# A change to a kernel

A Trainium2 kernel in raw Bass. Each change is traced through the code before it is run; then its result is given, and at the end why.

## The inputs

From the reference program:

~~~python
kernel_name = 'mk_gnn_resnorm_d4_gnn_r64_0a89d3'
~~~

The reference program's inputs, by name, type and shape:

~~~text
x: float32 [100000, 48]
src: int32 [25000]
dst: int32 [25000]
edge_attr_40: float32 [25000, 40]
edge_attr_48: float32 [25000, 48]
edge_weight: float32 [25000]
node_type_119: int32 [100000]
node_vec: float32 [100000]
L0_gnn_eps: float32 [1]
L1_gnn_W: float32 [48, 48]
L1_gnn_b: float32 [48]
L2_gnn_W: float32 [48, 48]
L2_gnn_b: float32 [48]
L3_gnn_W1: float32 [48, 40]
L3_gnn_b1: float32 [48]
L3_gnn_W2: float32 [48, 48]
L3_gnn_b2: float32 [48]
L3_gnn_emb: float32 [119, 32]
L3_gnn_adaptW: float32 [32, 32]
L3_gnn_gamma: float32 [48]
L3_gnn_beta: float32 [48]
~~~

## The kernel

This version passes the check below. Parts that the changes do not touch are left out, as marked.

~~~python
from contextlib import ExitStack, contextmanager
import concourse.bass as bass
from concourse import mybir
P = 128
D = 48
N = 100000
CN = 784
NP = P * CN
E = 25000
CE = 196
EP = P * CE
R = 28
H = 14
NBLK = CE // R
# ... lines 15 to 22 left out
Z = 120
# ... lines 24 to 43 left out
    def __init__(self, sem, step=1):
        self.sem, self.step, self.n, self.turn = sem, step, 0, 0
    def add(self):
        self.n += self.step
        return self.step
    def up(self, times=1):
        self.n += self.step * times
        return self.now()
# ... lines 52 to 66 left out
        before = {c: c.n for c in per}
# ... lines 68 to 75 left out
def bass_gnn(nc, A, OUT):
    ALU, ACT, X = mybir.AluOpType, mybir.ActivationFunctionType, mybir.AxisListType.X
    ctx = ExitStack()
    with ctx:
# ... lines 80 to 101 left out
        MG = sb("MG", [P, 1 + CE, D])
        M = MG[:, 1:1 + CE, :]
        XD = sb("XD", [P, CE, XW])
        XS = XD[:, :, 0:D]
# ... lines 106 to 110 left out
        du = sb("du", [P, 2, R, D])
        sq = sb("sq", [P, 2, R, D])
# ... lines 113 to 115 left out
        hT = sb("hT", [98, 2, 512])
        w1c = sb("w1c", [98, 96])
        mu = sb("mu", [P, 2, R])
        var = sb("var", [P, 2, R])
        std = sb("std", [P, 2, R])
# ... lines 121 to 128 left out
        pre = sb("pre", [P, CE])
# ... lines 130 to 145 left out
        w1b = sb("w1b", [97, 96])
        w2b = sb("w2b", [97, 96])
# ... lines 148 to 153 left out
        rows = sb("rows", [P, 3, D])
# ... lines 155 to 160 left out
        rbc = sb("rbc", [P, D])
# ... lines 162 to 166 left out
        su = sub[:, :, :].rearrange("p h w -> p (h w)")[:, 0:R * D].rearrange("p (c d) -> p c d", d=D)
# ... lines 168 to 202 left out
        ring4 = ring[:, :, :, :].rearrange("p h c w -> p (h c w)")[:, 0:4 * H * D].rearrange(
# ... lines 204 to 206 left out
        PS = ctx.enter_context(nc.psum_tensor("PS", [P, 8 * 512], F32))
        psT0, psT1, psA, psB, psC, psO0, psG, psS = (PS[:, k * 512:(k + 1) * 512] for k in range(8))
        psT = [psT0, psT1]
        psO = [psO0, psA, psB, psC, psS]
        muP = psG[:, 384:384 + 2 * R].rearrange("p (h c) -> p h c", h=2)
        srsP = psG[:, 440:440 + 2 * R].rearrange("p (h c) -> p h c", h=2)
        t0P = psS[:, 0:CE]
# ... lines 214 to 219 left out
        ROWS = tuple(f"rows{c}" for c in range(CE // H))
        S = {n: sem(n) for n in (
            "dve", "act", "pool",
            "look", "flag", "g_ld", "g_ask", "g_turned", "g_dve", "g_pool", "g_sorted", "g_places", "g_fill",
            "g_rows", "g_trans", "g_copied", "g_ea", "g_st", "g_free",
            "consts", "edges", "ea48", "init", "spread", "returned", "pool_turns", "pe_turns",
            "hot", "lane_ready", "lane_hot", "counted", "deg_done", "col_ready", "xa_ld0", "xa_ld1", "xa_done",
# ... lines 227 to 245 left out
        def _(sp):
# ... lines 247 to 259 left out
            for at, of in ((0, 0), (D + 1, D)):
                sp.dma_start(w1c[at:at + D, :], A["w1b"][of:of + D, :]).then_inc(consts.sem, consts.add())
            sp.dma_start(w1c[2 * D + 1:2 * D + 2, :], A["w1b"][2 * D:2 * D + 1, :]).then_inc(consts.sem, consts.add())
            for j, name in enumerate(("b2", "gamma", "beta")):
                sp.dma_start(rows[:, j, :], A[name].broadcast_to([P, D])).then_inc(consts.sem, consts.add())
            sp.dma_start(c2e[:, :], A["eps"].broadcast_to([P, 1])).then_inc(consts.sem, consts.add())
# ... lines 266 to 293 left out
            def load_edges(src, dst, weight, ea):
# ... lines 295 to 299 left out
                sp.dma_start(M, ea.rearrange("(p c) d -> p c d", p=P)).then_inc(ea48.sem, ea48.add())
# ... lines 301 to 402 left out
        def _(pool):
# ... lines 404 to 417 left out
            rows, xs_free = views(*ROWS), views("xs_free")[0]
            def gather_in_place(table, w, of, free=None):
                for c in range(CE // H):
                    if free:
                        pool.wait_ge(free.sem, free.up())
                    for t in range(c * H, c * H + H):
                        pool.indirect_dma_start(
                            XD[:, t, 0:w], None, table, bass.IndirectOffsetOnAxis(ap=of[:, t:t + 1], axis=0)
                                ).then_inc(rows[c].sem, rows[c].add())
# ... lines 427 to 432 left out
            def ring_used(h):
                pool.wait_ge(ring_read.sem, ring_read.up())
# ... lines 435 to 450 left out
            def scatter(table, rows_of=stage, halved=False):
                for c in range(CE // H):
                    h = c % 2
                    pool.wait_ge(rows_ready.sem, rows_ready.up())
                    for t in range(H):
                        if halved and c == 0 and t == H // 2:
                            pool.wait_ge(rows_ready.sem, rows_ready.up())
                        pool.indirect_dma_start(
                            table, bass.IndirectOffsetOnAxis(ap=put[:, c * H + t:c * H + t + 1], axis=0),
# ... lines 460 to 464 left out
            def sort_edges():
                g_own, g_fill, g_free = views("g_pool", "g_fill", "g_free")
                pool.wait_ge(S["g_places"], 1)
                with loop(pool, CE // H, {g_own: 1, g_fill: H, g_free: 1}) as c:
                    nc.gpsimd.tensor_copy(idx[:, 0, :], srcI[:, bass.ds(c * H, H)]).then_inc(g_own.sem, g_own.add())
                    pool.wait_ge(g_own.sem, g_own.now())
                    pool.sem_inc(S["pool_turns"], 1)
                    for t in range(H):
                        pool.indirect_dma_start(
                            ring[:, 0, t, 0:EW], None, A["erec"],
                            bass.IndirectOffsetOnAxis(ap=idx[:, 0, t:t + 1], axis=0)).then_inc(g_fill.sem, g_fill.add())
# ... lines 476 to 491 left out
            ring_read.n = CE // H
            pool.wait_ge(short_done.sem, short_done.up())
            scatter(X2)
            for h in range(2):
                pool.wait_ge(rec_st[h].sem, rec_st[h].up(NBLK))
# ... lines 497 to 500 left out
            pool.wait_ge(S["h2_st"], 16 * NBLK)
# ... lines 502 to 506 left out
        def _(act):
# ... lines 508 to 510 left out
            centered, var_ready, rows_new, scanned = views("centered", "var_ready", "rows_new", "scanned")
# ... lines 512 to 520 left out
            def before(c, h, to=maskT):
                nc.scalar.activation(terms[:, h, :, 0:1],
                                     MG[:, bass.ds(c * H, 1), :].rearrange("p c d -> p d c"), ACT.Copy
                                     ).then_inc(spread.sem, spread.add())
                nc.scalar.activation(to[:, :, 1:H + 1],
                                     cont[:, bass.ds(c * H, H)].unsqueeze(1).broadcast_to([P, D, H]),
                                     ACT.Copy).then_inc(spread.sem, spread.add())
            def give_back(c, h):
                act.wait_ge(scanned.sem, scanned.up())
                nc.scalar.activation(M[:, bass.ds(c * H, H), :],
                                     sums[:, h, :, 1:H + 1].rearrange("p d c -> p c d"), ACT.Copy
                                     ).then_inc(returned.sem, returned.add())
                act.wait_ge(returned.sem, returned.now())
            def squares(units):
                for h, u in units:
                    act.wait_ge(centered.sem, centered.up())
                    nc.scalar.activation(sq[:, h, :, :], u, ACT.Square).then_inc(S["squared"], 1)
            def roots(units, scale=1.0 / D):
                for h, u in units:
                    act.wait_ge(var_ready.sem, var_ready.up())
                    nc.scalar.activation(std[:, h, :], var[:, h, :], ACT.Sqrt, bias=lneps[:, 0:1],
                                         scale=scale).then_inc(S["std_ready"], 1)
            def norm(units, scale=1.0 / D):
                squares(units)
                roots(units, scale)
            def evacuate(groups=range(4), tall=96):
                for g in groups:
                    w = 256 if g == 3 else 512
                    act.wait_ge(trans.sem, trans.up())
                    nc.scalar.activation(hT[0:tall, g % 2, 0:w], psT[g % 2][0:tall, 0:w], ACT.Copy
                                         ).then_inc(S["hT_ready"], 1)
            def to_stage(of, i, halves=(0, 1)):
                if 0 in halves:
                    act.wait_ge(rows_new.sem, rows_new.up())
                for h in halves:
                    stage_free(h)
                    nc.scalar.activation(stage[:, h, :, :], of[:, bass.ds((2 * i + h) * H, H), :], ACT.Copy
# ... lines 558 to 561 left out
            pair = [(0, du[:, 0, :, :]), (1, du[:, 1, :, :])]
            xld = views("xa_ld0", "xa_ld1")
            def degrees(k):
                for h in range(2):
                    act.wait_ge(xld[h].sem, xld[h].up())
                    rows_of, cols = din[:, h, :].rearrange("p (c w) -> p c w", w=XW), bass.ds((k + h) * R, R)
                    nc.scalar.activation(rows_of[:, :, D + 2], cum[:, cols], ACT.Copy).then_inc(own.sem, own.add())
                    nc.scalar.activation(rows_of[:, :, D + 3], deg[:, cols], ACT.Copy).then_inc(own.sem, own.add())
# ... lines 570 to 590 left out
            for _ in range(DBLK // 2):
                norm(pair, c2s[:, 0:1])
            def to_stage1(c):
                if c % 2 == 0:
                    act.wait_ge(rows_new.sem, rows_new.up())
                h, cols = c % 2, bass.ds(c * H, H)
                stage_free(h)
                nc.scalar.activation(stage1[:, h, :, 0:D], XS[:, cols, :], ACT.Copy).then_inc(own.sem, own.add())
                nc.scalar.activation(stage1[:, h, :, D], XD[:, cols, D + 3], ACT.Copy).then_inc(own.sem, own.add())
                act.wait_ge(own.sem, own.now())
                act.sem_inc(S["rows_ready"], 1)
            for i in range(0, NBLK, 2):
                norm([(0, su[:, :, :])] + pair[1:] if i + 1 < NBLK else [(0, su[:, :, :])])
# ... lines 604 to 606 left out
            def short1(n):
# ... lines 608 to 610 left out
                evacuate(tall=97)
# ... lines 612 to 619 left out
            evacuate(tall=97)
# ... lines 621 to 644 left out
            def update():
                evacuate()
                norm(pair[:1])
            evacuate()
            for h, (a, b) in enumerate(FIRST):
                act.wait_ge(centered.sem, centered.up())
                nc.scalar.activation(sq[:, 0, a:b, :], du[:, 0, a:b, :], ACT.Square).then_inc(S["squared"], 1)
                act.wait_ge(var_ready.sem, var_ready.up())
                nc.scalar.activation(std[:, 0, a:b], var[:, 0, a:b], ACT.Sqrt, bias=lneps[:, 0:1], scale=1.0 / D
                                     ).then_inc(S["std_ready"], 1)
                act.wait_ge(rows_new.sem, rows_new.up())
                stage_free(h)
                nc.scalar.activation(stage[:, h, :, :], XS[:, h * H:(h + 1) * H, :], ACT.Copy).then_inc(S["rows_ready"], 1)
            for i in range(1, 4):
                update()
                to_stage(XS, i)
            update()
            update()
            to_stage(XS, 4)
            update()
            to_stage(XS, 5)
            to_stage(XS, 6, (0,))
# ... lines 667 to 669 left out
            for c in range(CE // H):
                h, cols = c % 2, slice(c * H, (c + 1) * H)
# ... lines 672 to 675 left out
                nc.scalar.activation(ring[:, h, :, D:RW], GX[:, cols, :], ACT.Copy).then_inc(own.sem, own.add())
                nc.scalar.activation(ring[:, h, :, 0:D], M[:, cols, :], ACT.Copy).then_inc(own.sem, own.add())
                act.wait_ge(own.sem, own.now())
                act.dma_start(recv[:, cols, :], ring[:, h, :, :]).then_inc(rec_st[h].sem, rec_st[h].add())
            to_stage(XS, 6, (1,))
            fill[0].n = fill[1].n = CE // 2 * 16
            rb_ld, h2_ready = views("rb_ld0", "rb_ld1"), views("h2_ready")[0]
            rb_st, (ring_read, h2_st) = views("rb_st0", "rb_st1"), views("ring_read", "h2_st")
            by_src = RECB.rearrange("(p c) w -> p c w", p=P)
            def dense_pair():
                squares(pair)
                for h in range(2):
                    act.wait_ge(var_ready.sem, var_ready.up())
                    nc.scalar.activation(std[:, h, :], var[:, h, :], ACT.Sqrt, bias=lneps[:, 0:1], scale=1.0 / D
                                         ).then_inc(own.sem, own.add())
                    nc.scalar.activation(std2[:, h, :], var[:, h, :], ACT.Sqrt, bias=eps2[:, 0:1],
                                         scale=(1.0 + EPS) / D).then_inc(own.sem, own.add())
                    act.wait_ge(own.sem, own.now())
                    act.sem_inc(S["std_ready"], 1)
                norm(pair)
            def records(c, h):
                cols = bass.ds(c * H, H)
                act.wait_ge(fill[h].sem, fill[h].up(H))
                act.dma_start(by_src[:, cols, :], ring[:, h, :, :]).then_inc(rb_st[h].sem, rb_st[h].add())
                nc.scalar.activation(nv[:, cols], ring[:, h, :, 2 * D], ACT.Copy).then_inc(own.sem, own.add())
                nc.scalar.activation(put4[:, cols], ring[:, h, :, PLACE], ACT.Copy).then_inc(own.sem, own.add())
                act.wait_ge(own.sem, own.now())
                act.sem_inc(S["ring_free"], 1)
                before(c, h)
                give_back(c, h)
            record_turn = {own: 4, scanned: 2, spread: 4, returned: 2, fill[0]: H, fill[1]: H, rb_st[0]: 1, rb_st[1]: 1}
            act.wait_ge(S["by_src"], 1)
            for i in range(REC_PAIRS):
                for h in range(2):
                    records(2 * i + h, h)
                dense_pair()
            for i in range(NBLK - REC_PAIRS):
                for h in range(2):
# ... lines 714 to 720 stand in the diff
                act.dma_start(back[:, h, :, :], by_src[:, bass.ds(c * H, H), :]).then_inc(rb_ld[h].sem, rb_ld[h].add())
            h2_rows = H2.rearrange("(p c) d -> p c d", p=P)
            for h in range(2):
                act.wait_ge(rb_st[h].sem, rb_st[h].now())
                load_back(h, h)
            for h in range(4):
                refill(h)
                act.sem_inc(S["h2_free"], 1)
            for i in range(NBLK):
                evacuate()
                cols = bass.ds(i * R, R)
                act.wait_ge(h2_ready.sem, h2_ready.up())
                act.dma_start(h2_rows[:, cols, :], M[:, cols, :]).then_inc(h2_st.sem, h2_st.add())
            for i in range(NBLK):
                norm(pair[:1])
                if i in SRC_PAIRS:
                    dense_pair()
            act.wait_ge(h2_st.sem, h2_st.now())
# ... lines 739 to 749 stand in the diff
                                     scale=1.0 / D).then_inc(S["std_ready"], 1)
                give_back(c, h)
                if not last:
                    load_back(c + 2, h)
            term_turn = {own: 2, scanned: 2, spread: 4, returned: 2, centered: 2, var_ready: 2, ring_read: 2,
                         rb_ld[0]: 1, rb_ld[1]: 1}
            for i in range(LAST_PAIRS):
                for h in range(2):
                    terms_of(2 * i + h, h)
                dense_pair()
            for i in range(NBLK - 1 - LAST_PAIRS):
# ... lines 761 to 764 left out
            for at, n in PIECES:
                for _ in range(2):
                    act.wait_ge(centered.sem, centered.up())
                    nc.scalar.activation(sq[:, 0, 0:n, :], halfP[:, 0:n, :], ACT.Square).then_inc(S["squared"], 1)
                    act.wait_ge(var_ready.sem, var_ready.up())
                    nc.scalar.activation(std[:, 0, 0:n], var[:, 0, 0:n], ACT.Sqrt, bias=lneps[:, 0:1], scale=1.0 / D
                                         ).then_inc(S["std_ready"], 1)
# ... lines 772 to 775 left out
                nc.scalar.activation(stage[:, h, off:off + n, :], XS[:, at:at + n, :], ACT.Copy
                                     ).then_inc(S["rows_ready"], 1)
        @block.tensor
        def _(pe):
            T = nc.tensor
            hot, ask, h_ready, hT_ready, mm_used = views("hot", "ask_pe", "h_ready", "hT_ready", "mm_used")
            ld = views("ld0", "ld1")
            pe.wait_ge(S["consts"], 16 * 25)
            pe.wait_ge(S["init"], 1)
            def flip():
                pe.wait_ge(ask.sem, ask.up())
                T.transpose(psG[0:D + 1, 0:P], tail[:, :], ident[:, :]).then_inc(S["pe_done"], 1)
            def flip_back(at):
                pe.wait_ge(ask.sem, ask.up())
                T.transpose(psG[:, P:P + D + 1], shT[:, at:at + P], ident[0:D + 1, 0:D + 1]).then_inc(S["pe_done"], 1)
            def product(blocks, weights, w=D, parts=False):
                tall = D + w
                def turn(k):
                    rows_of, h = blocks[k // 4]
# ... lines 795 to 800 stand in the diff
                    last.then_inc(S["trans"], 1)
                turn(0)
                turn(1)
                for k in range(4 * len(blocks)):
                    g = k % 4
                    pe.wait_ge(hT_ready.sem, hT_ready.up())
                    used = mm_used.up()
                    if k < 2:
                        pe.wait_ge(mm_used.sem, used)
                    elif k >= 5:
                        pe.wait_ge(mm_used.sem, used - 3)
                    for j in range(2 if g == 3 else 4):
                        last = T.matmul(psO[k % 5][:, j * 96:(j + 1) * 96], hT[0:tall + 1, g % 2, j * P:(j + 1) * P],
                                        weights[:, :], start=True, stop=True)
                    last.then_inc(S["mm"], 1)
                    if k + 2 < 4 * len(blocks):
                        if parts and k == 0:
                            pe.wait_ge(h_ready.sem, h_ready.up())
                        turn(k + 2)
            def sort_edges():
                g_ask, g_rows, g_copied = views("g_ask", "g_rows", "g_copied")
                for n in sort_turns()[0]:
                    pe.wait_ge(g_ask.sem, g_ask.up())
                    for h in range(2):
                        last = T.transpose(psT[0][:, h * P:(h + 1) * P], (vb, va)[n][:, h * P:(h + 1) * P], ident[:, :])
                    last.then_inc(S["g_turned"], 1)
                with loop(pe, CE // H, {g_rows: 1, g_copied: H}) as c:
                    pe.wait_ge(g_rows.sem, g_rows.up())
                    pe.sem_inc(S["pe_turns"], 1)
                    for t in range(H):
                        pe.wait_ge(g_copied.sem, g_copied.up())
                        pe.sem_inc(S["pe_turns"], 1)
                        T.transpose(psT[0][0:A_DIM, 0:P], ring[:, 0, t, D:D + A_DIM], ident[:, :]
# ... lines 834 to 839 left out
            T.matmul(psG[0:G, 0:Z], adT, embT, start=True, stop=True).then_inc(S["pe_done"], 1)
            pe.wait_ge(ask.sem, ask.up())
            T.matmul(psG[0:Z, 0:Z], embT, aez, start=True, stop=True).then_inc(S["pe_done"], 1)
# ... lines 843 to 846 left out
            def count_edges(g, start, stop):
# ... lines 848 to 850 left out
                for c in range(2):
                    last = T.matmul((psA, psB)[c][:, 0:CN // 2], ohp[:, lane_hot.n % 2, g, :],
                                    ohc[:, g, c * (CN // 2):(c + 1) * (CN // 2)],
                                    start=start, stop=stop, skip_group_check=True)
                last.then_inc(S["counted"], 1)
# ... lines 856 to 864 left out
            for n in sort_turns()[0]:
                pe.wait_ge(ask.sem, ask.up())
                for h in range(2):
                    last = T.transpose(psT[0][:, h * P:(h + 1) * P], (vb, va)[n][:, h * P:(h + 1) * P], ident[:, :])
                last.then_inc(S["pe_done"], 1)
            pe.wait_ge(ask.sem, ask.up())
            for a in range(2):
                last = T.transpose(psT[0][0:CE // 2, a * P:(a + 1) * P], zs[:, a * (CE // 2):(a + 1) * (CE // 2)], ident[:, :])
            last.then_inc(S["pe_done"], 1)
# ... lines 874 to 877 left out
            for i in range(NBLK):
                for _ in range(PER // 2):
                    product([(din[:, h, :], h) for h in range(2)], w1c, YW)
            hots, ma, mused = views("hots", "mlp_a", "mlp_used")
            mld = views("mlp_ld0", "mlp_ld1", "mlp_ld2")
            def hidden(k):
                pe.wait_ge(mld[k % 3].sem, mld[k % 3].up(2))
                pe.sem_inc(S["pe_turns"], 1)
                T.matmul(psA[0:2 * D, :], wm1[:, :], eaT[k % 3], start=True, stop=True).then_inc(S["mlp_t"], 1)
            def factors(k):
# ... lines 888 to 890 left out
                for c in range(min(8, CE - 8 * k)):
                    bank = ((psB, psC), (psO[0], psS))[k % 2][c // 4]
                    last = T.matmul(bank[:, c % 4 * Z:(c % 4 + 1) * Z], zT[:, k % 2, c * P:(c + 1) * P], logit[:, :],
                                    start=True, stop=True)
                last.then_inc(S["mlp_o"], 1)
                pe.wait_ge(ma.sem, ma.up())
                for j in range(4):
                    last = T.matmul((psG, psT[1])[k % 2][:, j * 2 * D:(j + 1) * 2 * D],
                                    h1T[:, k % 2, j * P:(j + 1) * P], wm2[:, :], start=True, stop=True)
                last.then_inc(S["mlp_g"], 1)
                if k + 1 < GROUPS:
                    hidden(k + 1)
            hidden(0)
            for k in range(GROUPS):
                factors(k)
# ... lines 906 to 922 stand in the diff
            flip_back(0)
        @block.vector
        def _(dve):
            V = nc.vector
            own, = views("dve")
            def one(instruction):
                instruction.then_inc(own.sem, own.add())
                dve.wait_ge(own.sem, own.now())
            def along(t, w=D):
                return t.unsqueeze(2).broadcast_to([P, t.shape[1], w])
            def down(t, n=R):
                return t.unsqueeze(1).broadcast_to([P, n, t.shape[1]])
            act_done, pe_done = views("act_done", "pe_done")
            ld, st, rows_in = views("ld0", "ld1"), views("st0", "st1"), views(*ROWS)
            squared, std_ready, mm, counted = views("squared", "std_ready", "mm", "counted")
            mm_used, spread, returned, scanned = views("mm_used", "spread", "returned", "scanned")
# ... lines 939 to 945 left out
            V.memset(hT[:, :, :], 1.0).then_inc(own.sem, own.add())
# ... lines 947 to 958 left out
            one(V.tensor_reduce(zcol[:, :], t1[:, 0:Z], X, ALU.add))
            one(V.tensor_scalar(rows[:, 0, :], rows[:, 0, :], 0.0, None, ALU.max))
            one(V.tensor_reduce(mu[:, 0, 0:1], rows[:, 0, :], X, ALU.add))
            one(V.scalar_tensor_tensor(rbc[:, :], mu[:, 0, 0:1].broadcast_to([P, D]), -1.0 / D, rows[:, 0, :],
                                       ALU.mult, ALU.add))
            dve.sem_inc(S["init"], 1)
            dve.sem_inc(mm_used.sem, mm_used.up(2))
# ... lines 966 to 970 left out
            one(V.tensor_reduce(carry[:, 0:1], end[:, :], X, ALU.add))
            one(V.tensor_copy(tail[:, :], carry[:, 0:1].broadcast_to([P, D + 1])))
            ask_pe()
            one(V.tensor_reduce(carry[0:1, 1:2], psG[0:1, 0:P], X, ALU.add))
# ... lines 975 to 977 left out
            def sort(own, ask, answered, pos):
                def one(instruction):
                    instruction.then_inc(own.sem, own.add())
                    dve.wait_ge(own.sem, own.now())
# ... lines 982 to 1015 left out
                for m in range(1, 16):
# ... lines 1017 to 1030 left out
                    elif m == 8:
# ... lines 1032 to 1074 left out
            def flipped(to, column):
                one(V.tensor_copy(tail[:, :], column.broadcast_to([P, D + 1])))
                ask_pe()
                one(V.tensor_copy(to[:, :], psG[0:D + 1, 0:P]))
            def order(key, after, before):
# ... lines 1080 to 1083 left out
                one(V.tensor_scalar(pre[:, :], key, key[:, 0:1], cont[:, 0:1], ALU.is_equal, ALU.mult))
                one(V.tensor_scalar(suf[:, :], key, key[:, CE - 1:CE], carry[:, 0:1], ALU.is_equal, ALU.mult))
                flipped(fullT, pre[:, CE - 1:CE])
# ... lines 1087 to 1112 left out
            for i in range(CE // R):
                for t in range(R):
                    g = t % 4
                    dve.wait_ge(counted.sem, counted.up())
                    V.tensor_scalar(ohc[:, g, :], iota[:, :], colf[:, bass.ds(i * R + t, 1)], None, ALU.is_equal
# ... lines 1118 to 1123 left out
            one(V.tensor_copy(tail[:, :], cum[:, CN - 1:CN].broadcast_to([P, D + 1])))
# ... lines 1125 to 1135 left out
            one(V.reciprocal(deg, deg))
# ... lines 1137 to 1141 left out
            def scan(h, by):
                part = slice(h * D * (H + 1), (h + 1) * D * (H + 1))
                return V.tensor_tensor_scan(sums_row[:, part], by[:, :, :].rearrange("p d c -> p (d c)"),
                                            terms_row[:, part], 0.0, ALU.mult, ALU.add)
            def summed(h, parts=3, by=maskT):
                dve.wait_ge(spread.sem, spread.up(parts))
# ... lines 1148 to 1159 left out
            for i in range(2 * NBLK):
                dve.wait_ge(rows_in[i].sem, rows_in[i].up(H))
                cols = bass.ds(i * H, H)
                V.tensor_tensor(terms[:, 0, :, 1:H + 1].rearrange("p d c -> p c d"), M[:, cols, :], XS[:, cols, :],
                                ALU.add
                                ).then_inc(own.sem, own.add())
                V.tensor_copy(maskC[:, :, 1:H + 1], cont[:, cols].unsqueeze(1).broadcast_to([P, D, H])
                              ).then_inc(own.sem, own.add())
                V.tensor_copy(zs[:, cols], XD[:, cols, D + 1].bitcast(I32)).then_inc(own.sem, own.add())
                one(V.tensor_copy(terms[:, 0, :, 0:1], MG[:, bass.ds(i * H, 1), :].rearrange("p c d -> p d c")))
# ... lines 1170 to 1172 left out
                one(V.tensor_copy(M[:, cols, :], sums[:, 0, :, 1:H + 1].rearrange("p d c -> p c d")))
# ... lines 1174 to 1182 left out
            def carries(with_counts, last=M[:, CE - 1, :]):
# ... lines 1184 to 1186 left out
                V.tensor_copy(tail[:, 0:D], last).then_inc(own.sem, own.add())
# ... lines 1188 to 1196 left out
            def carried(cols, mask=pre, n=R, work=su):
                one(V.tensor_tensor(work[:, :, :], along(mask[:, cols]), down(shift), ALU.mult))
                one(V.tensor_tensor(M[:, cols, :], M[:, cols, :], work[:, :, :], ALU.add))
            mean, inverse, shift = muP, srsP, carryP
            def norm(units, factor=None, free=False, stores=False, keep=None):
                for h, x, u, out in units:
                    V.tensor_reduce(mean[:, h, :], x, X, ALU.add).then_inc(own.sem, own.add())
                dve.wait_ge(own.sem, own.now())
                for h, x, u, out in units:
                    V.scalar_tensor_tensor(u, along(mean[:, h, :]), -1.0 / D, x, ALU.mult, ALU.add
                                           ).then_inc(S["centered"], 1)
                for h, x, u, out in units:
                    dve.wait_ge(squared.sem, squared.up())
                    if free:
                        dve.sem_inc(S["in_free"], 1)
                    V.tensor_reduce(var[:, h, :], sq[:, h, :, :], X, ALU.add).then_inc(S["var_ready"], 1)
                for h, x, u, out in units:
                    dve.wait_ge(std_ready.sem, std_ready.up())
                    V.reciprocal(inverse[:, h, :], std[:, h, :]).then_inc(own.sem, own.add())
                    if keep:
                        V.tensor_copy(keep(h), var[:, h, :]).then_inc(own.sem, own.add())
                dve.wait_ge(own.sem, own.now())
                for h, x, u, out in units:
                    if stores:
                        dve.wait_ge(st[h].sem, st[h].now())
                    if factor is None:
                        V.tensor_tensor(out, u, along(inverse[:, h, :]), ALU.mult).then_inc(own.sem, own.add())
                    else:
                        V.scalar_tensor_tensor(out, u, factor, along(inverse[:, h, :]), ALU.mult, ALU.mult
                                               ).then_inc(own.sem, own.add())
                dve.wait_ge(own.sem, own.now())
            NORM1, NORM2 = 3, 6
            DU = [du[:, h, :, :] for h in range(2)]
            DO = [do[:, h, :, :] for h in range(2)]
            pair = [(h, DU[h], DU[h], DO[h]) for h in range(2)]
            def wide(h, w):
                return din[:, h, 0:R * w].rearrange("p (c w) -> p c w", w=w)[:, :, 0:D]
# ... lines 1234 to 1240 left out
            for i in range(NBLK):
                for q in range(PER // 2):
                    for h in range(2):
                        dve.wait_ge(ld[h].sem, ld[h].up())
                    norm([(h, wide(h, XW), DU[h], do1[:, h, :, 0:D]) for h in range(2)], factor=c2e[:, 0:1], free=True,
                         stores=True)
                    for h in range(2):
                        V.tensor_copy(do1[:, h, :, D], deg[:, bass.ds((PER * i + 2 * q + h) * R, R)]
# ... lines 1249 to 1253 left out
            for i in range(0, NBLK, 2):
                units = []
                for h in range(min(2, NBLK - i)):
                    cols, work = bass.ds((i + h) * R, R), (su, DU[1])[h]
                    carried(cols, work=work)
                    for c in (2 * (i + h), 2 * (i + h) + 1):
                        dve.wait_ge(rows_in[c].sem, rows_in[c].up(H))
                    one(V.scalar_tensor_tensor(work[:, :, :], XS[:, cols, :], c2e[:, 0:1], M[:, cols, :],
                                               ALU.mult, ALU.add))
                    units.append((h, work[:, :, :], work[:, :, :], XS[:, cols, :]))
                norm(units)
                dve.sem_inc(S["rows_new"], len(units))
            def taken(h, x):
                for g in range(4):
                    n = 4 if g == 3 else 8
                    dve.wait_ge(mm.sem, mm.up())
                    V.scalar_tensor_tensor(DU[h][:, 8 * g:8 * g + n, :],
                                           psO[(4 * h + g) % 5][:, 0:n * D].rearrange("p (c d) -> p c d", d=D), 0.0,
                                           x(g, n), ALU.max, ALU.add).then_inc(mm_used.sem, mm_used.add())
            ring_read, = views("ring_read")
            def messages(h):
                dve.wait_ge(fill[h].sem, fill[h].up(H))
                V.tensor_tensor(terms[:, h, :, 1:H + 1].rearrange("p d c -> p c d"), ring[:, h, :, 0:D],
                                along(ring[:, h, :, D]), ALU.mult).then_inc(ring_read.sem, ring_read.add())
                dve.wait_ge(ring_read.sem, ring_read.now())
# ... lines 1279 to 1281 left out
            for i in range(NBLK):
                for q in range(PER // 2):
                    for h in range(2):
                        dve.wait_ge(ld[h].sem, ld[h].up())
                        taken(h, lambda g, n: wide(h, YW)[:, 8 * g:8 * g + n, :])
                        dve.wait_ge(mm_used.sem, mm_used.now())
                        dve.sem_inc(S["in_free"], 1)
                    norm(pair, stores=True)
# ... lines 1290 to 1299 left out
            V.memset(hT[96:98, :, :], 1.0).then_inc(own.sem, own.add())
# ... lines 1301 to 1308 left out
            one(V.reciprocal(t0[:, :], t0[:, :]))
# ... lines 1310 to 1320 left out
            def factors(k):
# ... lines 1322 to 1327 left out
                for c in range(n):
                    bank = ((psB, psC), (psO[0], psS))[k % 2][c // 4]
# ... lines 1330 to 1335 left out
                for a in range(n // 4):
                    V.tensor_tensor(gsum[:, a, :, :], gate[:, a, :, :], along(lg[:, 4 * a:4 * a + 4]), ALU.add
# ... lines 1338 to 1340 left out
                cols = slice(8 * k, 8 * k + n)
                one(V.tensor_tensor(GX[:, cols, 0:D], gsum[:, 0:n // 4, :, :].rearrange("p a c d -> p (a c) d"),
                                    along(t1[:, cols]), ALU.mult))
# ... lines 1344 to 1350 left out
            one(V.tensor_copy(t0P, t0[:, :]))
            messages(MESSAGES[GROUPS] % 2)
            dve.wait_ge(returned.sem, returned.now() + 2 * NBLK - 1)
            carries(False, sums[:, 1, :, H])
            dve.sem_inc(S["srt_ready"], 1)
            for a, b in FIRST:
                part = su[:, a:b, :]
                one(V.tensor_tensor(part, along(pre[:, a:b]), down(shift, b - a), ALU.mult))
                one(V.tensor_tensor(part, M[:, a:b, :], part, ALU.add))
                one(V.tensor_tensor(part, part, along(t0P[:, a:b]), ALU.mult))
                dve.sem_inc(S["h_ready"], 1)
            for n, (a, b) in enumerate(FIRST):
                for g in (2 * n, 2 * n + 1):
                    cols = slice(8 * g, min(8 * g + 8, R))
                    dve.wait_ge(mm.sem, mm.up())
                    V.scalar_tensor_tensor(DU[0][:, cols, :],
                                           psO[g][:, 0:(cols.stop - cols.start) * D].rearrange("p (c d) -> p c d", d=D),
                                           0.0, XS[:, cols, :], ALU.max, ALU.add).then_inc(mm_used.sem, mm_used.add())
                dve.wait_ge(mm_used.sem, mm_used.now())
                u = du[:, 0, a:b, :]
                one(V.tensor_reduce(mean[:, 0, a:b], u, X, ALU.add))
                V.scalar_tensor_tensor(u, along(mean[:, 0, a:b]), -1.0 / D, u, ALU.mult, ALU.add
                                       ).then_inc(S["centered"], 1)
                dve.wait_ge(squared.sem, squared.up())
                V.tensor_reduce(var[:, 0, a:b], sq[:, 0, a:b, :], X, ALU.add).then_inc(S["var_ready"], 1)
                dve.wait_ge(std_ready.sem, std_ready.up())
                one(V.reciprocal(inverse[:, 0, a:b], std[:, 0, a:b]))
                one(V.tensor_tensor(XS[:, a:b, :], u, along(inverse[:, 0, a:b]), ALU.mult))
                dve.sem_inc(S["rows_new"], 1)
            dve.wait_ge(returned.sem, returned.up(2 * NBLK))
            for i in range(1, NBLK):
                cols = bass.ds(i * R, R)
                carried(cols)
                one(V.tensor_tensor(su[:, :, :], M[:, cols, :], along(t0P[:, cols]), ALU.mult))
                dve.sem_inc(S["h_ready"], 1)
                taken(0, lambda g, n: XS[:, bass.ds(i * R + 8 * g, n), :])
                dve.wait_ge(mm_used.sem, mm_used.now())
                norm([(0, DU[0], DU[0], XS[:, cols, :])])
                dve.sem_inc(S["rows_new"], 1)
            one(V.tensor_tensor(M, XS[:, :, :], along(end[:, :]), ALU.mult))
            one(V.tensor_scalar(t0[:, :], end[:, :], -1.0, 1.0, ALU.mult, ALU.add))
            for f in range(D):
                V.tensor_tensor_scan(M[:, ::-1, f], t0[:, ::-1], M[:, ::-1, f], 0.0, ALU.mult, ALU.add
# ... lines 1394 to 1396 left out
            one(V.tensor_copy(tail[:, 0:D], M[:, 0, :]))
# ... lines 1398 to 1402 left out
            for i in range(NBLK):
                carried(bass.ds(i * R, R), suf)
# ... lines 1405 to 1425 left out
            V.tensor_copy(rbcP, rbc[:, :]).then_inc(own.sem, own.add())
            V.tensor_copy(gammaP, rows[:, 1, :]).then_inc(own.sem, own.add())
            one(V.tensor_copy(betaP, rows[:, 2, :]))
            dve.sem_inc(S["by_src"], 1)
            def dense_pair():
                for h in range(2):
                    dve.wait_ge(ld[h].sem, ld[h].up())
                    V.tensor_tensor(DU[h], wide(h, D), down(rbcP), ALU.add).then_inc(S["centered"], 1)
                for h in range(2):
                    dve.wait_ge(squared.sem, squared.up())
                    dve.sem_inc(S["in_free"], 1)
                    V.tensor_reduce(var[:, h, :], sq[:, h, :, :], X, ALU.add).then_inc(S["var_ready"], 1)
                for h in range(2):
                    dve.wait_ge(std_ready.sem, std_ready.up())
                    V.reciprocal(srsP[:, h, :], std[:, h, :]).then_inc(own.sem, own.add())
                    V.reciprocal(sr2[:, h, :], std2[:, h, :]).then_inc(own.sem, own.add())
                dve.wait_ge(own.sem, own.now())
                for h in range(2):
                    V.tensor_tensor(DU[h], DU[h], along(srsP[:, h, :]), ALU.mult).then_inc(own.sem, own.add())
                    one(V.tensor_tensor(sr2[:, h, :], sr2[:, h, :], std[:, h, :], ALU.mult))
                for h in range(2):
                    V.tensor_tensor(factorP[:, h, :, :], along(sr2[:, h, :]), down(gammaP), ALU.mult
                                    ).then_inc(own.sem, own.add())
                dve.wait_ge(own.sem, own.now())
                for h in range(2):
                    V.scalar_tensor_tensor(DU[h], factorP[:, h, :, :], 1.0, DU[h], ALU.add, ALU.mult).then_inc(own.sem, own.add())
                dve.wait_ge(own.sem, own.now())
                for h in range(2):
                    V.tensor_tensor(DU[h], DU[h], down(betaP), ALU.add).then_inc(own.sem, own.add())
                dve.wait_ge(own.sem, own.now())
                norm(pair, stores=True)
# ... lines 1457 to 1459 left out
            def records(h):
                dve.wait_ge(fill[h].sem, fill[h].up(H))
                V.tensor_tensor(terms[:, h, :, 1:H + 1].rearrange("p d c -> p c d"), ring[:, h, :, 0:D],
                                along(ring[:, h, :, DIS]), ALU.mult).then_inc(S["ring_read"], 1)
                dve.wait_ge(S["ring_read"], ring_read.up())
                summed(h, 2)
            pair_turn = {ld[0]: 1, ld[1]: 1, st[0]: 1, st[1]: 1, squared: 4, std_ready: 4}
            PAIR = 4 + 4 + 2 + 2 + 2 + NORM2
            record_turn = {fill[0]: H, fill[1]: H, spread: 4, ring_read: 2}
            for i in range(REC_PAIRS):
                for h in range(2):
                    records(h)
                dense_pair()
            for i in range(NBLK - REC_PAIRS):
                for h in range(2):
                    records(h)
            dve.wait_ge(returned.sem, returned.up(2 * NBLK))
            carries(True)
# ... lines 1478 to 1495 stand in the diff
            one(V.tensor_copy(tail[:, D:D + 1], cnt[:, CE - 1:CE]))
            ask_pe()
            one(V.tensor_copy(tailT[:, :], psG[0:D + 1, 0:P]))
            one(V.tensor_tensor_scan(shT[:, 1:P + 1], fullT[:, :], tailT[:, :], 0.0, ALU.mult, ALU.add))
            ask_pe()
            one(V.tensor_copy(carry[:, :], psG[:, P:P + D + 1]))
            one(V.scalar_tensor_tensor(cnt[:, :], pre[:, :], carry[:, D:D + 1], cnt[:, :], ALU.mult, ALU.add))
            one(V.tensor_scalar(t0[:, :], cnt[:, :], 1e-8, None, ALU.max))
            one(V.reciprocal(t0[:, :], t0[:, :]))
            one(V.tensor_tensor(pre[:, :], pre[:, :], t0[:, :], ALU.mult))
            for i in range(NBLK):
# ... lines 1507 to 1514 stand in the diff
            rb_ld, filled = views("rb_ld0", "rb_ld1"), views("h2_fill0", "h2_fill1", "h2_fill2", "h2_fill3")
            def terms_of(c, h):
                u, o, q = du[:, h, 0:H, :], do[:, h, 0:H, :], sq[:, h, 0:H, :]
# ... lines 1518 to 1527 stand in the diff
                dve.wait_ge(std_ready.sem, std_ready.up())
                one(V.reciprocal(srsP[:, h, 0:H], std[:, h, 0:H]))
                one(V.tensor_tensor(terms[:, h, :, 1:H + 1].rearrange("p d c -> p c d"), u, along(srsP[:, h, 0:H]),
                                    ALU.mult))
                summed(h, 2)
            term_turn = {own: 8, fill[0]: H, fill[1]: H, spread: 4, ring_read: 2, squared: 2, std_ready: 2,
                         rb_ld[0]: 1, rb_ld[1]: 1}
            for i in range(LAST_PAIRS):
                for h in range(2):
                    terms_of(2 * i + h, h)
                dense_pair()
            for i in range(NBLK - LAST_PAIRS):
                if i == NBLK - LAST_PAIRS - 1:
                    one(V.tensor_tensor(M[:, 0:H, :], M[:, 0:H, :], along(t0[:, 0:H]), ALU.mult))
                    one(V.tensor_tensor(M[:, 0:H, :], M[:, 0:H, :], XS[:, 0:H, :], ALU.add))
# ... lines 1543 to 1545 left out
            def norm_half(out, half):
                H = half.shape[1]
                one(V.tensor_reduce(mu[:, 0, 0:H], half, X, ALU.add))
                V.scalar_tensor_tensor(half, along(mu[:, 0, 0:H]), -1.0 / D, half, ALU.mult, ALU.add
                                       ).then_inc(S["centered"], 1)
                dve.wait_ge(squared.sem, squared.up())
                V.tensor_reduce(var[:, 0, 0:H], sq[:, 0, 0:H, :], X, ALU.add).then_inc(S["var_ready"], 1)
                dve.wait_ge(std_ready.sem, std_ready.up())
                one(V.reciprocal(srs[:, 0, 0:H], std[:, 0, 0:H]))
                one(V.tensor_tensor(out, half, along(srs[:, 0, 0:H]), ALU.mult))
            for at, n in PIECES:
                cols, half = slice(at, at + n), halfP[:, 0:n, :]
                one(V.tensor_tensor(half, along(pre[:, cols]), down(carry[:, 0:D], n), ALU.mult))
                if at < H:
                    one(V.tensor_tensor(half, M[:, cols, :], half, ALU.add))
                else:
                    if at == H:
                        dve.wait_ge(returned.sem, returned.up(2 * NBLK))
                    one(V.tensor_tensor(M[:, cols, :], M[:, cols, :], along(t0[:, cols]), ALU.mult))
                    one(V.tensor_tensor(half, M[:, cols, :], half, ALU.add))
                    one(V.tensor_tensor(half, half, XS[:, cols, :], ALU.add))
                norm_half(half, half)
                one(V.tensor_tensor(half, half, down(rows[:, 1, :], n), ALU.mult))
                one(V.tensor_tensor(half, half, down(rows[:, 2, :], n), ALU.add))
                one(V.tensor_tensor(half, half, XS[:, cols, :], ALU.add))
                norm_half(XS[:, cols, :], half)
                dve.sem_inc(S["rows_new"], 1)
def kernel(**inputs):
# ... lines 1574 to 1579 left out
    def padded(a, rows, width):
        out = np.zeros((rows, width), a.dtype)
# ... lines 1582 to 1585 left out
    def twice(w, b):
        out = np.zeros((97, 96), f32)
        out[0:D, 0:D] = w.T
        out[D:96, D:96] = w.T
# ... lines 1590 to 1608 left out
    arrays = {
# ... lines 1610 to 1618 left out
        "w1b": twice(f["L1_gnn_W"], f["L1_gnn_b"]), "w2b": twice(f["L2_gnn_W"], f["L2_gnn_b"]),
        "wm1": np.ascontiguousarray(f["L3_gnn_W1"].T), "bm1": f["L3_gnn_b1"][:, None],
        "wm2": np.concatenate([f["L3_gnn_W2"].T, f["L3_gnn_b2"][None]]),
        "embT": np.ascontiguousarray(padded(f["L3_gnn_emb"], Z, G).T),
        "adT": np.ascontiguousarray(f["L3_gnn_adaptW"].T),
# ... lines 1624 to 1634 left out
~~~

## The check

Each version is built for the chip and then run in the instruction-level simulator with its race detector on. The run must end, and the outputs must be finite and agree with the reference within bounds. A version can fail by a data race, a semaphore race, a deadlock, NaN or inf, wrong values, a read of memory that it has not written, or a refusal by the build. The simulator fills memory that was never written with NaN and refuses most reads of bytes that still belong to an earlier tile.

## Change 1, to the kernel above

~~~diff
--- before.py
+++ after.py
@@ -714,7 +714,7 @@
                     records(2 * (i + REC_PAIRS) + h, h)
             function(t0[:, :])
             def refill(h):
-                nc.scalar.activation(ring4[:, h, :, :], rows[:, 0, :].unsqueeze(1).broadcast_to([P, H, D]), ACT.Copy
+                nc.scalar.activation(ring4[:, h, :, :], rbc[:, :].unsqueeze(1).broadcast_to([P, H, D]), ACT.Copy
                                      ).then_inc(own.sem, own.add())
                 act.wait_ge(own.sem, own.now())
             def load_back(c, h):
@@ -739,11 +739,10 @@
             ring_read.n = 2 * CE // H
             def terms_of(c, h, last=False):
                 act.wait_ge(ring_read.sem, ring_read.up())
+                nc.scalar.activation(sq[:, h, 0:H, :], du[:, h, 0:H, :], ACT.Square).then_inc(S["squared"], 1)
                 if c + 4 < CE // H:
                     refill(c % 4)
                     act.sem_inc(S["h2_free"], 1)
-                act.wait_ge(centered.sem, centered.up())
-                nc.scalar.activation(sq[:, h, 0:H, :], du[:, h, 0:H, :], ACT.Square).then_inc(S["squared"], 1)
                 before(c, h)
                 act.wait_ge(var_ready.sem, var_ready.up())
                 nc.scalar.activation(std[:, h, 0:H], var[:, h, 0:H], ACT.Sqrt, bias=lneps[:, 0:1],
@@ -795,6 +794,8 @@
                     g = k % 4
                     if g == 0 and h is not None:
                         pe.wait_ge(ld[h].sem, ld[h].up())
+                    elif g == 0 and not parts:
+                        pe.wait_ge(h_ready.sem, h_ready.up())
                     for j in range(2 if g == 3 else 4):
                         at = 2 * (4 * g + j) * w
                         last = T.transpose(psT[g % 2][0:tall, j * P:(j + 1) * P], rows_of[:, at:at + tall], ident[:, :])
@@ -906,17 +907,17 @@
             flip()
             flip_back(0)
             su_rows = su[:, :, :].rearrange("p c d -> p (c d)")
-            def products(weights, parts=False):
-                for i in range(NBLK):
-                    pe.wait_ge(h_ready.sem, h_ready.up())
-                    product([(su_rows, None)], weights, D, parts and i == 0)
-            products(w1b, True)
+            pe.wait_ge(h_ready.sem, h_ready.up())
+            product([(su_rows, None)], w1b, D, True)
+            for i in range(1, NBLK):
+                product([(su_rows, None)], w1b)
             flip()
             flip_back(1)
             flip()
             flip()
             flip_back(0)
-            products(w2b)
+            du_rows = du[:, 1, :, :].rearrange("p c d -> p (c d)")
+            product([((su_rows, du_rows)[i % 2], None) for i in range(NBLK)], w2b)
             flip()
             flip_back(0)
             flip()
@@ -1478,18 +1479,26 @@
             one(V.tensor_copy(t0[:, :], cnt[:, :]))
             ask_act()
             one(V.reciprocal(t0P, t0[:, :]))
+            def mean_of(i):
+                cols, work = slice(i * R, (i + 1) * R), (su, DU[1])[i % 2]
+                one(V.tensor_tensor(work, along(pre[:, cols]), down(shift), ALU.mult))
+                one(V.tensor_tensor(work, M[:, cols, :], work, ALU.add))
+                one(V.tensor_tensor(work, work, along(t0P[:, cols]), ALU.mult))
+                dve.sem_inc(S["h_ready"], 1)
+            mean_of(0)
             for i in range(NBLK):
-                cols = bass.ds(i * R, R)
-                carried(cols)
-                one(V.tensor_tensor(su[:, :, :], M[:, cols, :], along(t0P[:, cols]), ALU.mult))
-                dve.sem_inc(S["h_ready"], 1)
+                cols = slice(i * R, (i + 1) * R)
+                if i + 1 < NBLK:
+                    mean_of(i + 1)
                 for g in range(4):
                     n = 4 if g == 3 else 8
                     dve.wait_ge(mm.sem, mm.up())
-                    V.tensor_scalar(M[:, bass.ds(i * R + 8 * g, n), :],
-                                    psO[g][:, 0:n * D].rearrange("p (c d) -> p c d", d=D), 0.0, None, ALU.max
-                                    ).then_inc(mm_used.sem, mm_used.add())
+                    V.tensor_scalar(M[:, i * R + 8 * g:i * R + 8 * g + n, :],
+                                    psO[(4 * i + g) % 5][:, 0:n * D].rearrange("p (c d) -> p c d", d=D), 0.0, None,
+                                    ALU.max).then_inc(mm_used.sem, mm_used.add())
                 dve.wait_ge(mm_used.sem, mm_used.now())
+                one(V.tensor_reduce(mean[:, 0, :], M[:, cols, :], X, ALU.add))
+                one(V.scalar_tensor_tensor(M[:, cols, :], along(mean[:, 0, :]), -1.0 / D, M[:, cols, :], ALU.mult, ALU.add))
                 dve.sem_inc(S["h2_ready"], 1)
             counts(nv[:, :])
             V.memset(shT[:, 0:1], 0.0).then_inc(own.sem, own.add())
@@ -1507,8 +1516,12 @@
                 cols = bass.ds(i * R, R)
                 for c in (2 * i, 2 * i + 1):
                     dve.wait_ge(rows_in[c].sem, rows_in[c].up(H))
-                one(V.tensor_tensor(DU[0], XS[:, cols, :], M[:, cols, :], ALU.add))
-                norm([(0, DU[0], DU[0], XS[:, cols, :])])
+                V.tensor_tensor(DU[0], XS[:, cols, :], M[:, cols, :], ALU.add).then_inc(S["centered"], 1)
+                dve.wait_ge(squared.sem, squared.up())
+                V.tensor_reduce(var[:, 0, :], sq[:, 0, :, :], X, ALU.add).then_inc(S["var_ready"], 1)
+                dve.wait_ge(std_ready.sem, std_ready.up())
+                one(V.reciprocal(inverse[:, 0, :], std[:, 0, :]))
+                one(V.tensor_tensor(XS[:, cols, :], DU[0], along(inverse[:, 0, :]), ALU.mult))
                 if i in SRC_PAIRS:
                     dense_pair()
             one(V.memset(maskT[:, :, 0:1], 0.0))
@@ -1518,10 +1531,6 @@
                 dve.wait_ge(rb_ld[h].sem, rb_ld[h].up())
                 dve.wait_ge(filled[c % 4].sem, filled[c % 4].up(H))
                 V.tensor_tensor(u, ring4[:, c % 4, :, :], back[:, h, :, 0:D], ALU.add).then_inc(S["ring_read"], 1)
-                dve.wait_ge(S["ring_read"], ring_read.up())
-                one(V.tensor_reduce(muP[:, h, 0:H], u, X, ALU.add))
-                V.scalar_tensor_tensor(u, along(muP[:, h, 0:H]), -1.0 / D, u, ALU.mult, ALU.add
-                                       ).then_inc(S["centered"], 1)
                 dve.wait_ge(squared.sem, squared.up())
                 V.tensor_reduce(var[:, h, 0:H], q, X, ALU.add).then_inc(S["var_ready"], 1)
                 one(V.tensor_tensor(u, u, back[:, h, :, D:2 * D], ALU.mult))
~~~

### Trace

1. The diff, hunk by hunk.
- ACT `refill`: the source of `ring4` changes from `rows[:, 0, :]` to `rbc[:, :]`.
- ACT `terms_of`: the `centered` wait goes, and the Square of `du` into `sq` moves ahead of the refill, behind `ring_read`.
- PE `turn`: at g == 0 with no `h` and no `parts`, a wait on `h_ready`.
- PE products: w1b becomes seven one-block products; w2b becomes one product of seven blocks, alternating `su_rows` and `du_rows`.
- DVE `mean_of`: runs one block ahead, writing su or DU[1] and reading pre, carryP (`shift`), M and `t0P`. Evacuation reads `psO[(4 * i + g) % 5]`. M is centred through `mean` (psG) before `h2_ready`.
- DVE second-layer norm: centring is dropped, and the add increments `centered`.
- DVE `terms_of`: the `ring_read` wait, reduce and centring are dropped.

2. Refill. Does `rbc` hold data, and is it legal for ACT? `one(V.scalar_tensor_tensor(rbc[:, :], mu[:, 0, 0:1]...` writes relu(b2) minus its mean before `dve.sem_inc(S["init"], 1)`. `V.tensor_copy(rbcP, rbc[:, :])` still reads it late in the kernel. The broadcast keeps shape [P, H, D] in SBUF. Nothing printed overwrites it.

3. `terms_of`. ACT waits `ring_read` from base 2 * CE // H = 28: 14 messages plus 14 records. DVE's add into `u` is increment 29 for c = 0, 30 for c = 1, and 42 for c = 13. Does DVE's later `u * back` still follow its own write of `u`, now that its wait is gone? The Trainium skill's Vector page says queue order alone does not make a same-engine read-after-write safe. Here `dve.wait_ge(squared.sem, squared.up())` stands between them; `squared` rises only when an ACT Square that itself waited for `ring_read` completes. That chain orders the pair. The refill also stays behind `ring_read`, so `ring4[c % 4]` has been read by then.

4. `centered` counts. `terms_of` loses one increment on DVE and one wait on ACT per chunk, so the counts still pair, and `norm_half` starts from equal counts. The `term_turn` dictionaries still list `centered: 2` and `own: 8`, but the printed loops are plain `range` loops that do not use them. Lines 761 to 764 are left out.

5. Second-layer norm. The add writes DU[0] and increments `centered`; ACT's `norm(pair[:1])` waits for it, squares, and increments `squared`. DVE then reduces `sq[:, 0]` into `var`, waits `std_ready`, takes the reciprocal under `one`, and multiplies DU[0]. The read of DU[0] is ordered through `squared`. One centered, squared, var_ready and std_ready each per block matches ACT.

6. Arithmetic of the missing means. The stored M rows are now centred by the reduce and the -1.0 / D step. XS rows come from layer-norm outputs without an affine part, so their mean is near zero. `dense_pair` already adds only the centred `rbcP` to its table rows. The `back` rows were filled through `ring[:, h, :, 0:D]` from M, which spreads normalised XS rows. The fill lines are left out, but nothing printed contradicts the algebra.

7. PE `h_ready` counts. For w1b's first block there is an explicit wait, and a second at `if parts and k == 0`: two, matching the two sem_incs over FIRST. `turn(0)` with parts true adds none. Blocks 1 to 6 wait once each, as DVE increments once each. For w2b, k = 0, 4, ..., 24 give seven waits against seven `mean_of` calls. These agree.

8. Source buffers of w2b. `mean_of(2)` rewrites su. Has PE finished transposing block 0? DVE has passed the `mm` waits for k = 0 to 3 in trip i = 0. Product k = 3 needs its `hT_ready`, hence the completed transpose of group 3. So su is free. DU[1] is rewritten by `mean_of(3)` after k = 7 in the same manner.

9. Banks of w2b. `matmul(psO[k % 5][:, j * 96:(j + 1) * 96]` now runs k from 0 to 27, where a one-block product stopped at k = 3. `psO = [psO0, psA, psB, psC, psS]`, so k = 4 goes to psS, columns 0 to 383. k = 9, 14, 19 and 24 go there too. DVE reads `psO[(4 * i + g) % 5]`: block 1, g = 0 is index 4, so the rotation agrees.
Slot reuse: k >= 5 waits `used - 3`. With DVE's initial 2, that means group k - 5 is evacuated, so product output does not overwrite product output.

10. What else lives in psS? `t0P = psS[:, 0:CE]` takes columns 0 to 195. `one(V.reciprocal(t0P, t0[:, :]))` fills it just before `mean_of(0)`, and every `mean_of` reads `along(t0P[:, cols])`. The old loop used only `psO[g]` with g up to 3, so psS was left alone. Matmul k = 4, with start=True and four 96-column pieces, covers all 196 of these columns.

11. Is k = 4 ordered against the reads? `mean_of(1)` ends with its `h_ready` increment, and `turn(4)` waits for that, so `t0P` has been read for blocks 0 and 1. `mean_of(2)` opens DVE's trip i = 1. By then DVE has waited `mm` only for k = 0 to 3.
On PE, k = 4 waits for `hT_ready`, which ACT raises after the transpose of group 4, itself issued after matmul k = 2. The mm_used branch does nothing for k = 4, since it is neither below 2 nor at least 5. The next `h_ready` wait is in `turn(8)`, issued after k = 6. So nothing makes k = 4 wait for `mean_of(2)`'s read of `t0P[:, 56:84]`, and nothing makes that read wait for k = 4.

12. Consequence. PE writes psS while DVE may be reading psS: the same bytes, bank and partitions, unordered. The Trainium skill's PSUM page says a TensorE write against a VectorE read in one bank and quadrant is a collision that the chip does not arbitrate. For block 3 and later, `t0P` has been replaced by raw product values, because `mean_of(3)` follows the `mm` waits for k = 4 to 7. The means would then be scaled by garbage, giving wrong values.

13. Remaining places. `mean` in psG columns 384 onward is not written by PE in this phase. ACT's DMA of M waits for `h2_ready`, which follows the centring under `one`. No fault there.

14. Forecast. Two faults share one cause, psS joining the rotation while it still holds `t0P`. The unordered write at k = 4 against the read in `mean_of(2)` comes first and exists on every schedule, since no semaphore chain joins them; the race detector should report it. The wrong values from block 3 onward come later.

Verdict before the run: it fails with a data race (chance of passing: 3 in 100).

### Result

The version failed with a data race.

~~~text
PsumBankConflict: PSUM bank conflict (core 0): DVE READ(PS) and the earlier PE WRITE(PS) both use PSUM bank 7, partitions 0-31, and nothing orders them: the earlier instruction is PE instruction #1779 and engine DVE is only synchronized with PE instructions through #1771.
Prior Instruction I-9783 :  PE Matmult out=[dt.float32@PS_set+3872:[[4096, 128], [1, 96]]] in=[dt.float32@w2b_set:[[96, 97], [1, 96]], dt.float32@hT_set+384:[[1024, 97], [1, 128]]] start_tensor_calc=True stop_tensor_calc=True tile_size=(128, 128) tile_position=(0, 0)  update:S[mm]++1
Current Instruction I-14369 : DVE TensorTensor wait:S[dve]>=1300 out=[dt.float32@sub_set:[[1440, 128], [1, 1344]]] in=[dt.float32@sub_set:[[1440, 128], [1, 1344]], dt.float32@PS_set+3640:[[4096, 128], [1, 28], [0, 48]]] op=AluOpType.mult  update:S[dve]++1
~~~

## Trying a fix

Steps 10 to 12 found it. Offset 3872 is `psS` plus 288, piece j = 3 of a k = 4 matmul; 3640 is `t0P[:, 56:84]` in `mean_of(2)`. The repair must keep w2b's rotation off bank 7 and protect bank reuse, which also preserves anything else resident there.

~~~diff
--- before.py
+++ after.py
@@ -788,5 +788,5 @@
                 pe.wait_ge(ask.sem, ask.up())
                 T.transpose(psG[:, P:P + D + 1], shT[:, at:at + P], ident[0:D + 1, 0:D + 1]).then_inc(S["pe_done"], 1)
-            def product(blocks, weights, w=D, parts=False):
+            def product(blocks, weights, w=D, parts=False, banks=5):
                 tall = D + w
                 def turn(k):
@@ -809,8 +809,8 @@
                     if k < 2:
                         pe.wait_ge(mm_used.sem, used)
-                    elif k >= 5:
-                        pe.wait_ge(mm_used.sem, used - 3)
+                    elif k >= banks:
+                        pe.wait_ge(mm_used.sem, used - (banks - 2))
                     for j in range(2 if g == 3 else 4):
-                        last = T.matmul(psO[k % 5][:, j * 96:(j + 1) * 96], hT[0:tall + 1, g % 2, j * P:(j + 1) * P],
+                        last = T.matmul(psO[k % banks][:, j * 96:(j + 1) * 96], hT[0:tall + 1, g % 2, j * P:(j + 1) * P],
                                         weights[:, :], start=True, stop=True)
                     last.then_inc(S["mm"], 1)
@@ -918,5 +918,5 @@
             flip_back(0)
             du_rows = du[:, 1, :, :].rearrange("p c d -> p (c d)")
-            product([((su_rows, du_rows)[i % 2], None) for i in range(NBLK)], w2b)
+            product([((su_rows, du_rows)[i % 2], None) for i in range(NBLK)], w2b, banks=4)
             flip()
             flip_back(0)
@@ -1495,5 +1495,5 @@
                     dve.wait_ge(mm.sem, mm.up())
                     V.tensor_scalar(M[:, i * R + 8 * g:i * R + 8 * g + n, :],
-                                    psO[(4 * i + g) % 5][:, 0:n * D].rearrange("p (c d) -> p c d", d=D), 0.0, None,
+                                    psO[g][:, 0:n * D].rearrange("p (c d) -> p c d", d=D), 0.0, None,
                                     ALU.max).then_inc(mm_used.sem, mm_used.add())
                 dve.wait_ge(mm_used.sem, mm_used.now())
~~~

The w2b matmuls use only `psO[0]` to `psO[3]`, so `t0P` in bank 7 stays whole. From k = 4, `used - 2` with the initial two credits requires group k - 4 to be evacuated, and DVE reads `psO[g]` accordingly. Earlier products keep five banks. DVE finishes `mean_of(i + 1)` before trip i evacuates, so no circular wait appears. The remaining risk is a hidden fault in the shortened centring, whose algebra rests partly on omitted lines. Chance of passing: 84 in 100.

The patched version passed the check.

The pass confirms that the w2b product runs without `psS` and that the shortened centring agrees within the bounds; the patched version was not run on a chip. The patch cures the fault, since no matmul of w2b writes the bank of `t0P`. It gives up the fifth bank there, so a matmul may run one group less ahead of the evacuation. The printed w1b calls stay below k = 4 and need no mending. The hunks were tested only together.

## Why change 1 failed

The PSUM page of the Trainium skill gives the rule: a TensorE write and a VectorE read in one bank and quadrant at the same time raise a hardware error and can return wrong data, so on a chip this unordered pair could collide (not run). The one-block w2b products stopped at k = 3, which kept them out of `psS`. From block 3 on, `t0P` is overwritten anyway.

The trace in hindsight. The forecast of a data race was right. Steps 10 and 11 decided it: they name `t0P[:, 56:84]`, k = 4 and `mean_of(2)`. The recounts hold: `h_ready` has seven waits for seven increments in w2b, `ring_read` runs from 29 to 42, and k = 9, 14, 19 and 24 also used `psS`. The wrong values of step 12 were not reached in the failing run; the patched version leaves `psS` alone and passes. Step 6 rested on left-out fill lines for the `back` rows; the patch leaves that algebra unchanged, so the pass settles that doubt and those of steps 2 to 5 for the simulator.

To carry over. When short products are merged into a longer one, run the bank index past its old maximum and check whether each newly reached PSUM bank holds a live value under another name, whether semaphores order the accesses to that value with the matmul, and, where the bytes overlap, whether its last read comes before the matmul.
